# A change to a kernel

A Trainium2 kernel in Tile for eight cores. Each change is traced through the code before it is run; then its result is given, and at the end why.

## The inputs

From the reference program:

~~~python
kernel_name = 'mk_macaron_d1_jaxref_r4_fe6fb5'
~~~

The reference program's inputs, by name, type and shape, before any split over the cores:

~~~text
L0_attn_u: bfloat16 [2, 1024, 512]
L0_attn_W_in: bfloat16 [2320, 512]
L0_attn_conv_w: bfloat16 [1280, 1, 4]
L0_attn_conv_b: bfloat16 [1280]
L0_attn_dt_bias: bfloat16 [16]
L0_attn_A_log: bfloat16 [16]
L0_attn_D: bfloat16 [16]
L0_attn_norm_w: bfloat16 [1024]
L0_attn_W_out: bfloat16 [512, 1024]
L0_ffn_W_router: bfloat16 [512, 8]
L0_ffn_We_gate: bfloat16 [8, 512, 352]
L0_ffn_We_up: bfloat16 [8, 512, 352]
L0_ffn_We_down: bfloat16 [8, 352, 512]
L0_ffn_Ws_gate: bfloat16 [512, 704]
L0_ffn_Ws_up: bfloat16 [512, 704]
L0_ffn_Ws_down: bfloat16 [704, 512]
~~~

## The kernel

This version passes the check below. Parts that the changes do not touch are left out, as marked.

~~~python
import contextlib
import numpy as np
import ml_dtypes
import concourse.bass as bass
import concourse.tile as tile
from concourse import mybir
from concourse.replica_groups import get_cc_xor_peer_info
F32 = mybir.dt.float32
BF = mybir.dt.bfloat16
I32 = mybir.dt.int32
AF = mybir.ActivationFunctionType
OP = mybir.AluOpType
AX = mybir.AxisListType
NE, DE, DS, D = 8, 352, 704, 512
HALO = 4
CAP = 96
EC = 3
T1 = 256 + HALO
GROUPS = [list(range(8))]
def input_shard_spec():
    return {}
def kernel(tc, ins, outs):
    nc = tc.nc
    out = outs[0]
    u = ins["L0_attn_u"][:, :, :].rearrange("b s d -> (b s) d")
    W_in, W_out = ins["L0_attn_W_in"], ins["L0_attn_W_out"]
    P = 128
    i = np.arange(P)
    eye_d = nc.inline_tensor(np.eye(P).astype(ml_dtypes.bfloat16), name="eye")
    NH = NE * HALO
    cst = np.zeros((P, NH + 3 * P), np.float32)
    cst[CAP:CAP + HALO, 0:NH] = np.tile(np.eye(HALO), (1, NE))
    cst[:, NH:NH + CAP] = i[None, :CAP] + 1.0
    cst[:, NH + CAP:NH + 128] = 1000.0
    cst[:, NH + 128:NH + 256] = (i[:, None] > i[None, :])
    cst[:, NH + 256:NH + 384] = (i[:, None] <= i[None, :])
    cst_d = nc.inline_tensor(cst.astype(ml_dtypes.bfloat16), name="cst")
    msk = np.zeros((8 * P, 6), np.float32)
    for r in range(8):
        q = r % 4
        msk[r * P:(r + 1) * P, 0] = 0.0 if q == 0 else 1.0
        for k in range(3):
            msk[r * P:(r + 1) * P, 1 + k] = 1.0 if k < q else 0.0
        msk[r * P:(r + 1) * P, 4] = i < 64
        msk[r * P:(r + 1) * P, 5] = i >= 64
    msk_d = nc.inline_tensor(msk, name="msk")
    pid = nc.partition_id()
    with tc.sbuf_pool(name="w", bufs=1) as W, \
            tc.sbuf_pool(name="a", bufs=1) as A, \
            tc.psum_pool(name="ps", bufs=4) as PS:
        def wk(shape, dt=F32):
            return PS.tile(shape, dt, tag="wk", name="wk")
        def acc(shape, dt=F32):
            return PS.tile(shape, dt, tag="acc", name="acc")
        def warm(n):
            pw_ = wk([P, P])
            for _ in range(n):
                tc.keep_in_program_order(nc.tensor.matmul(pw_[:], lhsT=ident, rhs=ident, start=True, stop=True))
        stage = contextlib.ExitStack()
        L2 = stage.enter_context(tc.sbuf_pool(name="l2", bufs=1))
        f1s = contextlib.ExitStack()
        F1 = f1s.enter_context(tc.sbuf_pool(name="f1", bufs=1))
        H1 = f1s.enter_context(tc.sbuf_pool(name="h1", bufs=3))
        wr = W.tile([P, 4, NE], BF, name="wr")
        x_h = F1.tile([P, D], BF, name="x_h")
        nc.vector.memset(x_h[:], 0.0)
        x_m = F1.tile([P, 2, D], BF, name="x_m")
        id_t = W.tile([P, 3 * P], BF, name="id_t")
        cb_t = W.tile([P, NH + 5 * P], BF, name="cb_t")
        nc.scalar.dma_start(out=id_t[:, 0:P], in_=eye_d[:, :])
        nc.scalar.dma_start(out=cb_t[:, 0:NH + 3 * P], in_=cst_d[:, :])
        for c in range(2):
            nc.sync.dma_start(out=x_m[:, c, :], in_=u[bass.ds(pid * 256 + c * P, P), :])
        nc.sync.dma_start(out=x_h[0:HALO, :], in_=u[bass.ds((pid * 256 + 2048 - HALO) % 2048, HALO), :])
        nc.sync.dma_start(out=wr[:], in_=ins["L0_ffn_W_router"][:, :].rearrange("(k p) e -> p k e", p=P))
        ident, ident0, ident2 = id_t[:, 0:P], id_t[:, 0:2 * P], id_t[:, 2 * P:]
        hslot, slots = cb_t[0:CAP + HALO, 0:NH], cb_t[:, NH:NH + CAP + HALO]
        sgt, tri, trio = (cb_t[:, NH + a0 * P:NH + a1 * P] for a0, a1 in ((1, 2), (2, 3), (2, 4)))
        ones, onesd = cb_t[:, NH + 3 * P:NH + 4 * P], cb_t[:, NH + 4 * P:]
        nc.gpsimd.memset(ones, 1.0)
        nc.gpsimd.memset(onesd, 1.0 / D)
        nc.gpsimd.memset(id_t[:, P:2 * P], 0.0)
        nc.gpsimd.tensor_scalar_mul(ident2, ident, 2.0)
        sg = W.tile([P, 4, 6 * P], BF, name="sg")
        su = W.tile([P, 4, 6 * P], BF, name="su")
        sd = W.tile([P, 6, D], BF, name="sd")
        eg = W.tile([P, 4, NE * DE + 32], BF, name="eg")
        eu = W.tile([P, 4, NE * DE + 32], BF, name="eu")
        ed = W.tile([P, NE * EC, D], BF, name="ed")
        nc.vector.memset(eg[:, :, NE * DE:], 0.0)
        nc.gpsimd.memset(sg[:, :, DS:], 0.0)
        nc.gpsimd.memset(su[:, :, DS:], 0.0)
        nc.gpsimd.memset(sd[64:, 5, :], 0.0)
        nc.vector.memset(eu[:, :, NE * DE:], 0.0)
        wsg = ins["L0_ffn_Ws_gate"][:, :].rearrange("(k p) h -> p k h", p=P)
        wsu = ins["L0_ffn_Ws_up"][:, :].rearrange("(k p) h -> p k h", p=P)
        for a0, a1 in ((0, 256), (256, DS)):
            nc.sync.dma_start(out=sg[:, :, a0:a1], in_=wsg[:, :, a0:a1])
            nc.sync.dma_start(out=su[:, :, a0:a1], in_=wsu[:, :, a0:a1])
        wsd = ins["L0_ffn_Ws_down"]
        nc.sync.dma_start(out=sd[:, 0:5, :], in_=wsd[0:640, :].rearrange("(m p) d -> p m d", p=P))
        nc.sync.dma_start(out=sd[0:64, 5, :], in_=wsd[640:704, :])
        weg, weu = ins["L0_ffn_We_gate"], ins["L0_ffn_We_up"]
        wed = ins["L0_ffn_We_down"]
        winT = W.tile([P, 4, 2320], BF, name="winT")
        woT = W.tile([P, 8, D], BF, name="woT")
        mk = W.tile([P, 6], F32, name="mk")
        cw = W.tile([P, 10, 4], BF, name="cw")
        cbias = W.tile([P, 10], BF, name="cbias")
        nw = W.tile([P, 8], BF, name="nw")
        hp = W.tile([1, 48], BF, name="hp")
        for e in range(NE):
            nc.sync.dma_start(out=eg[:, :, e * DE:(e + 1) * DE], in_=weg[e].rearrange("(k p) h -> p k h", p=P))
            nc.sync.dma_start(out=eu[:, :, e * DE:(e + 1) * DE], in_=weu[e].rearrange("(k p) h -> p k h", p=P))
            nc.sync.dma_start(out=ed[:, e * EC:e * EC + 2, :], in_=wed[e, 0:256, :].rearrange("(m p) d -> p m d", p=P))
            nc.sync.dma_start(out=ed[0:96, e * EC + 2, :], in_=wed[e, 256:352, :])
            if e == 1:
                nc.sync.dma_start(out=mk[:], in_=msk_d[bass.ds(pid * P, P), :])
                nc.sync.dma_start(out=cw[:], in_=ins["L0_attn_conv_w"][:, :, :].rearrange("(k p) o t -> p k (o t)", p=P))
                nc.sync.dma_start(out=cbias[:], in_=ins["L0_attn_conv_b"][:].rearrange("(k p) -> p k", p=P))
                nc.sync.dma_start(out=nw[:], in_=ins["L0_attn_norm_w"][:].rearrange("(k p) -> p k", p=P))
                for j, nm in enumerate(("L0_attn_dt_bias", "L0_attn_A_log", "L0_attn_D")):
                    nc.sync.dma_start(out=hp[:, j * 16:(j + 1) * 16], in_=ins[nm][:].rearrange("(o k) -> o k", o=1))
        for r0, r1 in ((1024, 2320), (0, 1024)):
            nc.sync.dma_start_transpose(out=winT[:, :, r0:r1], in_=W_in[r0:r1, :])
        nc.sync.dma_start_transpose(out=woT[:], in_=W_out[:, :])
        cs = W.tile([P, NE], F32, name="cs")
        nhalf = W.tile([P, 4], F32, name="nhalf")
        nc.vector.memset(nhalf[:], -0.5)
        phase = {"load": None, "acts": []}
        def nosync(later, earlier):
            tc.add_manual_dep(later.ins, earlier.ins.name,
                              mybir.DependencyInfo(mybir.DependencyClass.NoSync, mybir.DependencyReason.DATA), reason="table set")
        def tset(name):
            ld = nc.scalar.preload_act_table_set(name)
            for a_ in phase["acts"]:
                nosync(ld, a_)
            phase["load"], phase["acts"] = ld, []
        def act(*args, **kw):
            a_ = nc.scalar.activation(*args, **kw)
            nosync(a_, phase["load"])
            phase["acts"].append(a_)
            return a_
        SILU, EXPS = "silu_and_others", "natural_log_exp_and_others"
        tset(SILU)
        def rsqrt_pow(dst, src, n):
            return nc.gpsimd.tensor_tensor(dst, src, nhalf[:src.shape[0], :n], OP.pow)
        def route(F, lg, n, tag, cmb, mask=None, half=None):
            top = F.tile([P, n, 8], F32, name="top_" + tag)
            sel = F.tile([P, n, NE], F32, name="sel_" + tag)
            two = F.tile([P, n, 8], F32, name="two_" + tag)
            nc.vector.memset(two[:], -3.0e38)
            for j in range(n):
                nc.vector.max(top[:, j, :], lg[:, j, :])
            ex = F.tile([P, n, NE], F32, name="ex_" + tag)
            nc.vector.tensor_tensor(ex[:], lg[:], top[:, :, 0:1].to_broadcast([P, n, NE]), OP.subtract)
            th = F.tile([P, n, NE], F32, name="th_" + tag)
            if half is None:
                act(th[:], ex[:], AF.Tanh, scale=0.5)
            for j in range(0 if half is None else n):
                act(th[:, j, :], ex[:, j, :], AF.Tanh, scale=half[:, j:j + 1])
            yield
            nc.vector.tensor_copy(two[:, :, 0:2], top[:, :, 0:2])
            for j in range(n):
                nc.vector.match_replace(sel[:, j, :], two[:, j, :], lg[:, j, :], -3.0e38)
            nc.vector.tensor_tensor(sel[:], sel[:], lg[:], OP.not_equal)
            if mask is not None:
                nc.vector.tensor_copy(mask[:], sel[:, 0:2, :])
            yield
            nc.vector.tensor_scalar(ex[:], th[:], -1.0, 1.0, OP.mult, OP.add)
            nc.vector.reciprocal(ex[:], ex[:])
            nc.vector.scalar_tensor_tensor(ex[:], th[:], 1.0, ex[:], OP.add, OP.mult)
            sm = F.tile([P, n], F32, name="sm_" + tag)
            nc.vector.tensor_reduce(sm[:], ex[:], AX.X, OP.add)
            yield
            nc.vector.reciprocal(sm[:], sm[:])
            nc.vector.tensor_tensor(sel[:], sel[:], ex[:], OP.mult)
            nl = cmb.shape[3]
            wb = sm[:, :].unsqueeze(2).to_broadcast([P, n, NE])
            if nl == 1:
                nc.vector.tensor_tensor(cmb[:, :, :, 0], sel[:], wb, OP.mult)
            else:
                nc.vector.tensor_tensor(sel[:], sel[:], wb, OP.mult)
                nc.vector.tensor_copy(cmb[:, :, :, 0], sel[:])
                nc.vector.tensor_tensor(cmb[:, :, :, 1], sel[:], cmb[:, :, :, 0], OP.subtract)
            yield
        hselw = W.tile([HALO, CAP + HALO], BF, name="hselw")
        nc.vector.memset(hselw[:], 0.0)
        nc.vector.tensor_copy(hselw[:, CAP:], ident[:HALO, :HALO])
        hsel = hselw[:]
        class Moe:
            def __init__(self, F, H, halo, xn, xT, cmb, sdt, tag, nb=3):
                self.nb = nb
                self.F, self.H, self.halo, self.xn, self.xT, self.cmb, self.sdt = F, H, halo, xn, xT, cmb, sdt
                self.w = w = CAP + halo
                self.msk = F.tile([P, 2, NE], BF, name="msk" + tag)
                self.q = F.tile([P, 2, NE], BF, name="q" + tag)
                self.G = [F.tile([P, NE, w], BF, name=f"G{c}" + tag) for c in range(2)]
                self.S = F.tile([w, NE, halo + 256], BF, name="S" + tag)
                self.gate = F.tile([w, NE], F32, name="gate" + tag)
                self.xg = F.tile([P, 4, NE, w], BF, name="xg" + tag)
                self.m1 = F.tile([1, 1], F32, name="m1" + tag)
                self.flag = F.tile([1, 1], I32, name="flag" + tag)
                if halo:
                    for k in range(4):
                        nc.vector.tensor_copy(self.xg[:, k, :, CAP:], xT[:, k, 0:halo].unsqueeze(1).to_broadcast([P, NE, halo]))
                    nc.vector.tensor_copy(self.S[:, :, 0:halo], hslot.rearrange("p (e t) -> p e t", e=NE))
            def place(self):
                msk, w = self.msk, self.w
                pq = wk([P, 3, NE])
                nc.tensor.matmul(pq[:, 0, :], lhsT=tri, rhs=msk[:, 0, :], start=True, stop=True)
                nc.tensor.matmul(pq[:, 1, :], lhsT=ones, rhs=msk[:, 0, :], start=True, stop=False)
                nc.tensor.matmul(pq[:, 1, :], lhsT=tri, rhs=msk[:, 1, :], start=False, stop=True)
                for c in range(2):
                    nc.tensor.matmul(pq[:, 2, :], lhsT=ones, rhs=msk[:, c, :], start=c == 0, stop=c == 1)
                nc.vector.tensor_tensor(self.q[:], pq[:, 0:2, :], msk[:], OP.mult)
                self.hot(0)
                nc.vector.tensor_reduce(self.m1[:], pq[0:1, 2, :], AX.X, OP.max)
                nc.vector.tensor_scalar(self.flag[:], self.m1[:], float(CAP), None, OP.is_gt)
            def hot(self, hf):
                es, w = slice(4 * hf, 4 * hf + 4), self.w
                for c in range(2):
                    nc.vector.tensor_tensor(self.G[c][:, es], slots[:, :w].unsqueeze(1).to_broadcast([P, 4, w]),
                                            self.q[:, c, es].unsqueeze(2).to_broadcast([P, 4, w]), OP.is_equal)
            def gather(self, hf):
                es = slice(4 * hf, 4 * hf + 4)
                for k in range(4):
                    px_ = wk([P, 4, self.w])
                    for c in range(2):
                        nc.tensor.matmul(px_[:].rearrange("p e s -> p (e s)"), lhsT=self.xn[c][:, k * P:(k + 1) * P],
                                         rhs=self.G[c][:, es, :].rearrange("p e s -> p (e s)"), start=c == 0, stop=c == 1)
                    if k % 2:
                        nc.vector.tensor_copy(self.xg[:, k, es, 0:CAP], px_[:, :, 0:CAP])
                    else:
                        nc.scalar.copy(self.xg[:, k, es, 0:CAP], px_[:, :, 0:CAP])
                if hf == 0 and self.halo:
                    self.hot(1)
            def gates(self):
                nl = self.cmb.shape[3]
                pg_ = wk([self.w, NE, nl])
                if self.halo:
                    nc.tensor.matmul(pg_[:].rearrange("p e l -> p (e l)"), lhsT=hsel, rhs=self.cmb[:HALO, 2].rearrange("p e l -> p (e l)"),
                                     start=True, stop=False)
                for e in range(NE):
                    for c in range(2):
                        nc.tensor.matmul(pg_[:, e, :], lhsT=self.G[c][:, e, :], rhs=self.cmb[:, c, e, :],
                                         start=c == 0 and not self.halo, stop=c == 1 and (not self.halo or e == NE - 1))
                if nl == 1:
                    nc.vector.tensor_copy(self.gate[:], pg_[:, :, 0])
                else:
                    nc.vector.tensor_reduce(self.gate[:], pg_[:], AX.X, OP.add)
            def sT(self, hf):
                pt = wk([self.w, 4, 2, P], BF)
                for e in range(4):
                    for c in range(2):
                        nc.tensor.transpose(pt[:, e, c, :], self.G[c][:, 4 * hf + e, :], ident)
                nc.scalar.copy(self.S[:, 4 * hf:4 * hf + 4, self.halo:], pt[:].rearrange("p e c t -> p e (c t)"))
            def ups(self, e, exact):
# ... lines 259 to 264 left out
                s_ = self.H.tile([P, EC, self.w], self.sdt, tag="es", name="es")
                h_ = self.H.tile([P, EC, self.w], BF, tag="eh", name="eh")
# ... lines 267 to 270 left out
            def downs(self, e, h_):
                py = wk([self.w, D])
                for j in range(EC):
                    w_ = min(P, DE - j * P)
                    self.pin = nc.tensor.matmul(py[:], lhsT=h_[:w_, j, :], rhs=ed[:w_, e * EC + j, :], start=j == 0, stop=j == EC - 1)
                y_ = self.H.tile([self.w, D], BF, tag="ey", bufs=self.nb, name="ey")
                nc.scalar.mul(y_[:], py[:], self.gate[:, e:e + 1])
                return y_
            def overflow(self, add):
                F, H = self.F, self.H
                rv = nc.values_load(self.flag[:], min_val=0, max_val=1)
                with tc.If(rv != 0):
                    go = F.tile([P, 2, NE], F32, name="go")
                    gs = F.tile([P, 2, NE], F32, name="gs")
# ... lines 285 to 287 left out
                    with tc.For_i(0, NE, 1) as e:
                        ho = []
                        for j in range(EC):
# ... lines 291 to 296 left out
                            s_ = H.tile([P, 256], self.sdt, tag="os", bufs=1, name="os")
                            h_ = H.tile([P, 256], BF, tag=f"oh{j}", bufs=1, name="oh")
# ... lines 299 to 325 left out
                def prev():
                    ys[e] = self.downs(e, hs.pop(e))
                    scat(e - 2, ys.pop(e - 2))
                    scat(e - 1, ys.pop(e - 1))
                return prev, lambda: scat(e, ys.pop(e))
        chunks = []
        for m in range(6):
            w_ = P
            chunks.append((sg, su, m * P, w_, sd[:w_, m, :], []))
        for m in range(NE * EC):
            e, j = divmod(m, EC)
            w_ = min(P, DE - j * P)
            chunks.append((eg, eu, e * DE + j * P, w_, ed[:w_, m, :], [(0, w_, e)]))
        NCH = len(chunks)
        def ffn(H, xT, T, cbr, seq, down, hdt, late_ok=False, keep=False, depth=1):
            pend = []
            for item in seq:
                if callable(item):
                    item()
                    continue
                ci, (a0, a1) = item
                g_, u_, c0, w_, dw, segs = chunks[ci]
                n = a1 - a0
                pg, pu = wk([P, n]), wk([P, n])
                for k in range(4):
                    nc.tensor.matmul(pg[:w_, :], lhsT=g_[:, k, c0:c0 + w_], rhs=xT[:, k, a0:a1], start=k == 0, stop=k == 3)
                for k in range(4):
                    nc.tensor.matmul(pu[:w_, :], lhsT=u_[:, k, c0:c0 + w_], rhs=xT[:, k, a0:a1], start=k == 0, stop=k == 3)
                if late_ok and a0 == P:
                    h_ = H.tile([P, P], BF, tag=f"hl{ci}", bufs=1, name="s_")
                else:
                    h_ = H.tile([P, T], hdt if segs else BF, tag="s" if segs else "h2", name="s_")
                act(h_[:w_, :n], pg[:w_, :], AF.Silu)
                nc.vector.tensor_tensor(h_[:w_, :n], h_[:w_, :n], pu[:w_, :], OP.mult)
                if segs:
                    h2 = H.tile([P, T], BF, tag="h2", name="h2")
                    for p0, p1, e in reversed(segs):
                        nc.vector.tensor_tensor(h2[0:p1, :n], h_[0:p1, :n], cbr[0:p1, e, a0:a1], OP.mult)
                    h_ = h2
                pend.append((ci, h_, w_, dw, a0, a1))
                if len(pend) > depth:
                    down(*pend.pop(0))
            if keep:
                return lambda pin: [down(*p_, pin=pin) for p_ in pend]
            while pend:
                down(*pend.pop(0))
        t1 = [(HALO, P), (HALO + P, P), (0, HALO)]
        rows1 = [(x_m[:, 0, :], P), (x_m[:, 1, :], P), (x_h[:], P)]
        mv = F1.tile([P, 3, 2], F32, name="mv")
        rs = F1.tile([P, 3], F32, name="rs")
        xns = [F1.tile([P, D], BF, name=f"xn{j}") for j in range(3)]
        for js in ((0, 1), (2,)):
            for j in js:
                st = F1.tile([P, 6], F32, name=f"st{j}")
                b_ = nc.vector.bn_stats(st[:], rows1[j][0])
                if j == 2:
                    nosync(b_, rsA)
                nc.vector.bn_aggr(mv[:, j, :], st[:])
            sl = slice(js[0], js[-1] + 1)
            rsA = nc.vector.tensor_scalar_add(rs[:, sl], mv[:, sl, 1], 1e-5)
            rsqrt_pow(rs[:, sl], rs[:, sl], len(js))
            for j in js:
                nc.vector.tensor_scalar(xns[j][:], rows1[j][0], mv[:, j, 0:1], rs[:, j:j + 1], OP.subtract, OP.mult)
        xrT = F1.tile([P, 4, T1], BF, name="xrT")
        xT = F1.tile([P, 4, T1], BF, name="xT")
        def tp(dst, rows, tiles, T, eng):
            for hf in range(2):
                pt = wk([P, 2, T], BF)
                for kk in range(2):
                    k = hf * 2 + kk
                    for ap, (c0, n) in zip(rows, tiles):
                        nc.tensor.transpose(pt[:, kk, c0:c0 + n], ap[:, k * P:(k + 1) * P], ident[:, :n])
                if eng[hf] == "v":
                    nc.vector.tensor_copy(dst[:, 2 * hf:2 * hf + 2, :], pt[:])
                else:
                    nc.scalar.copy(dst[:, 2 * hf:2 * hf + 2, :], pt[:])
        nA = HALO + P
        poA = [acc([P, 2, nA]) for _ in range(2)]
        poB = acc([P, 4, P])
        zrow = F1.tile([1, 512], BF, name="zrow")
        nc.vector.memset(zrow[:], 0.0)
        for p_ in (poA[0][:], poA[1][:], poB[:]):
            n_ = p_.shape[1] * p_.shape[2]
            nc.tensor.matmul(p_.rearrange("p a b -> p (a b)"), lhsT=ones[0:1, :], rhs=zrow[:, :n_], start=True, stop=False)
        tp(xrT, [ap for ap, _ in rows1], t1, T1, "aa")
        warm(15)
        tp(xT, xns, t1, T1, "va")
        warm(6)
        pl = wk([P, 4, NE])
        for j, (c0, r) in enumerate(t1):
            for k in range(4):
                nc.tensor.matmul(pl[:r, j, :], lhsT=xrT[:, k, c0:c0 + r], rhs=wr[:, k, :], start=k == 0, stop=k == 3)
        for k in range(4):
            nc.tensor.matmul(pl[:, 3, :], lhsT=ones, rhs=wr[:, k, :], start=k == 0, stop=k == 3)
        cmb1 = F1.tile([P, 3, NE, 2], BF, name="cmb1")
        moe1 = Moe(F1, H1, HALO, xns, xT, cmb1, F32, "1", NE)
        def router1():
            lg = F1.tile([P, 3, NE], F32, name="lg1")
            nc.vector.memset(lg[:], 0.0)
            nc.vector.tensor_copy(cs[:], pl[:, 3, :])
            nm = F1.tile([P, 3], F32, name="nm")
            nc.vector.tensor_scalar_mul(nm[:], mv[:, :, 0], -1.0)
            for j, (c0, r) in enumerate(t1):
                nc.vector.scalar_tensor_tensor(lg[:r, j, :], cs[:r], nm[:r, j:j + 1], pl[:r, j, :], OP.mult, OP.add)
            yield
            nc.vector.tensor_tensor(lg[:], lg[:], rs[:, :].unsqueeze(2).to_broadcast([P, 3, NE]), OP.mult)
            rt = route(F1, lg, 3, "1", cmb1, moe1.msk)
            next(rt)
            yield
            next(rt)
            moe1.place()
            yield
            for _ in rt:
                pass
            yield
            moe1.gather(0)
            yield
        hpb = W.tile([P, 48], F32, name="hpb")
        Dcol = W.tile([P, 1, 8], F32, name="Dcol")
        cwf = W.tile([P, 10, 4], F32, name="cwf")
        cbf = W.tile([P, 10], F32, name="cbf")
        nwf = W.tile([P, 8], F32, name="nwf")
        identf = W.tile([P, P], F32, name="identf")
        nc.gpsimd.tensor_copy(identf[:], ident)
        dg = W.tile([P, 10, 4, P], BF, name="dg")
        dD = W.tile([P, 8, P], BF, name="dD")
        def to_cols(dst, src):
            v = src.rearrange("p k (j two) -> p k j two", two=2)
            nc.vector.tensor_scalar_mul(dst, v[:, :, :, 0], mk[:, 4:5])
            return nc.vector.scalar_tensor_tensor(dst, v[:, :, :, 1], mk[:, 5:6], dst, OP.mult, OP.add)
        def setup():
            php = wk([P, 48])
            nc.tensor.matmul(php[:], lhsT=ones[0:1, :], rhs=hp[:], start=True, stop=True)
            nc.vector.tensor_copy(hpb[:], php[:])
            to_cols(Dcol[:], hpb[:, 32:48].unsqueeze(1))
            nc.gpsimd.tensor_copy(cwf[:], cw[:])
            nc.gpsimd.tensor_copy(cbf[:], cbias[:])
            nc.gpsimd.tensor_copy(nwf[:], nw[:])
            for k in (8, 0, 1, 2, 3, 4, 5, 6, 7, 9):
                for t in range(4):
                    nc.gpsimd.tensor_scalar_mul(dg[:, k, t, :], ident, cwf[:, k, t:t + 1])
        nm3 = A.tile([P, 2], F32, name="nm3")
        st3 = A.tile([P, 2, 6], F32, name="st3")
        mv3 = A.tile([P, 2, 2], F32, name="mv3")
        rs3 = A.tile([P, 2], F32, name="rs3")
        scB, dnB = {}, {}
        laterB = []
        def down1(ci, h_, w_, dw, a0, a1, pin=None):
            for k in range(4):
                lw_ = dw[:, k * P:(k + 1) * P]
                if a0 == 0:
                    m_ = nc.tensor.matmul(poA[k // 2][:, k % 2, :], lhsT=lw_, rhs=h_[:w_, 0:nA], start=False, stop=False)
                    if pin is not None:
                        nosync(m_, pin)
                if a1 == T1:
                    m_ = nc.tensor.matmul(poB[:, k, :], lhsT=lw_, rhs=h_[:w_, nA - a0:T1 - a0], start=False, stop=ci == 5 and k == 3)
                    if ci == 5 and k == 3:
                        nosync(m_, scB[0])
                        nosync(m_, dnB[0])
                    dnB[0] = m_
                if ci == 0:
                    kx = slice(k * P, (k + 1) * P)
                    nc.tensor.matmul(poA[k // 2][:, k % 2, HALO:], lhsT=x_m[:, 0, kx], rhs=ident2, start=False, stop=False)
                    nc.tensor.matmul(poA[k // 2][:, k % 2, 0:HALO], lhsT=x_h[:, kx], rhs=ident2[:, :HALO], start=False, stop=False)
                    nc.tensor.matmul(poB[:, k, :], lhsT=x_m[:, 1, kx], rhs=ident2, start=False, stop=False)
        r1 = router1()
        def step(g):
            return lambda: next(g, None)
        def scat1(e, y_):
            for k in range(4):
                m_ = nc.tensor.matmul(poA[k // 2][:, k % 2, :], lhsT=y_[:, k * P:(k + 1) * P], rhs=moe1.S[:, e, 0:nA], start=False,
                                      stop=e == NE - 1 and k % 2 == 1)
                if k == 0:
                    nosync(m_, moe1.pin)
            laterB.append((e, y_))
        def scat1_b(n):
            for _ in range(n):
                e, y_ = laterB.pop(0)
                for k in range(4):
                    scB[0] = nc.tensor.matmul(poB[:, k, :], lhsT=y_[:, k * P:(k + 1) * P], rhs=moe1.S[:, e, nA:T1], start=False, stop=False)
        def over1(c, py, go):
            yo = H1.tile([P, D], F32, tag="yo", bufs=1, name="yo")
            nc.vector.tensor_scalar_mul(yo[:], py[:], go)
            for k in range(4):
                dst = poA[k // 2][:, k % 2, HALO:] if c == 0 else poB[:, k, :]
                nc.tensor.matmul(dst, lhsT=yo[:, k * P:(k + 1) * P], rhs=identf[:], start=False, stop=False)
        x1HL = L2.tile([P, 2, 4, T1], BF, name="x1HL", tag="x1HL")
        xcs = L2.tile([P, 2, 4, T1], BF, name="xcs", tag="xcs")
        xn2T = L2.tile([P, 4, T1], BF, name="xn2T", tag="xn2T")
        x1T, x1lo = x1HL[:, 0], x1HL[:, 1]
        def ln2_part(b):
            c0, n = (0, nA) if b == 0 else (nA, P)
            src = [poA[0][:], poA[1][:]] if b == 0 else [poB[:, 0:2, :], poB[:, 2:4, :]]
            cl = slice(c0, c0 + n)
            if b == 0:
                nc.vector.tensor_scalar_mul(x1T[:, 0:2, cl], src[0], 0.5)
                nc.scalar.mul(x1T[:, 2:4, cl], src[1], 0.5)
            else:
                nc.scalar.mul(x1T[:, :, cl], poB[:], 0.5)
            pm = wk([P, n])
            for k in range(4):
                nc.tensor.matmul(pm[:], lhsT=onesd, rhs=x1T[:, k, cl], start=k == 0, stop=k == 3)
            yield
            for hf in range(2):
                ks = slice(2 * hf, 2 * hf + 2)
                nc.vector.tensor_tensor(xcs[:, 0, ks, cl], x1T[:, ks, cl], pm[:].unsqueeze(1).to_broadcast([P, 2, n]), OP.subtract)
                nc.scalar.square(xcs[:, 1, ks, cl], xcs[:, 0, ks, cl])
            yield
            pv = wk([P, 2])
            grp = [(0, HALO + b * P, P)] + ([(1, 0, HALO)] if b == 0 else [])
            for j, t0, r in grp:
                for k in range(4):
                    nc.tensor.matmul(pv[:r, j:j + 1], lhsT=xcs[:, 1, k, t0:t0 + r], rhs=onesd[:, 0:1], start=k == 0, stop=k == 3)
            rv = L2.tile([P, 2], F32, name=f"rv{b}")
            if b == 0:
                nc.vector.memset(rv[:], 1.0)
            for j, t0, r in grp:
                nc.vector.tensor_scalar_add(rv[:r, j:j + 1], pv[:r, j:j + 1], 1e-5)
            ng = len(grp)
            pw = rsqrt_pow(rv[:, :ng], rv[:, :ng], ng)
            if b == 0:
                nc.vector.tensor_scalar_mul(rv[:, 1:2], rv[:, 1:2], mk[:, 0:1])
            yield
            pr = wk([P, n])
            for j, t0, r in grp:
                nc.tensor.matmul(pr[:, t0 - c0:t0 - c0 + r], lhsT=rv[:r, j:j + 1].to_broadcast([r, P]), rhs=identf[:r, :r],
                                 start=True, stop=True)
            xo = nc.vector.tensor_tensor(xn2T[:, :, cl], xcs[:, 0, :, cl], pr[:].unsqueeze(1).to_broadcast([P, 4, n]), OP.mult)
            yield pw, xo
            for hf in range(2):
                ks = slice(2 * hf, 2 * hf + 2)
                s_ = src[hf][:, :, HALO:] if b == 0 else src[hf]
                m_ = slice(HALO + b * P, HALO + (b + 1) * P)
                nc.vector.scalar_tensor_tensor(x1lo[:, ks, m_], s_, 0.5, x1T[:, ks, m_], OP.mult, OP.subtract)
        LATE1 = 3
        seq1 = []
        for ci in range(6):
            seq1 += [(ci, (0, T1 if ci < LATE1 else nA)), step(r1)]
        gA, gB = ln2_part(0), ln2_part(1)
        first1 = ffn(H1, xT, T1, None, seq1, down1, F32, keep=True, depth=2)
        for _ in r1:
            pass
        moe1.overflow(over1)
        prev, last1 = moe1.run(scat1, True, first1, setup)
        tail = [(ci, (nA, T1)) for ci in range(LATE1, 6)]
        ffn(H1, xT, T1, None, [prev, tail[0], last1, step(gA), lambda: scat1_b(3), tail[1], step(gA), lambda: scat1_b(3), step(gA),
                             lambda: scat1_b(2), tail[2], step(gA)], down1, F32)
        f1s.close()
        mbs = contextlib.ExitStack()
        MB = mbs.enter_context(tc.sbuf_pool(name="mb", bufs=1, reuse_waits="tile"))
        tset(EXPS)
        Aneg = MB.tile([P, 16], F32, name="Aneg")
        act(Aneg[:], hpb[:, 16:32], AF.Exp)
        dts = MB.tile([P, 2, 16], F32, name="dts")
        a_bf = MB.tile([P, 2, 16], BF, name="a_bf")
        al = [MB.tile([P, 16, P], BF, name=f"al{c}", tag=f"al{c}") for c in range(2)]
        def dt_part(c):
            pdt = wk([P, 16])
            for k in range(4):
                nc.tensor.matmul(pdt[:], lhsT=xn2T[:, k, HALO + c * P:HALO + (c + 1) * P], rhs=winT[:, k, 2304:2320],
                                 start=k == 0, stop=k == 3)
            dtr = MB.tile([P, 16], F32, name=f"dtr{c}")
            d_ = nc.vector.tensor_tensor(dtr[:], pdt[:], hpb[:, 0:16], OP.add)
            ab = MB.tile([P, 16], F32, name=f"ab{c}")
            nc.scalar.activation(ab[:], dtr[:], AF.Abs)
            act(ab[:], ab[:], AF.Exp, scale=-1.0)
            act(ab[:], ab[:], AF.Ln, bias=1.0)
            nc.vector.scalar_tensor_tensor(dts[:, c, :], dtr[:], 0.0, ab[:], OP.max, OP.add)
            nc.vector.scalar_tensor_tensor(a_bf[:, c, :], dts[:, c, :], -1.0, Aneg[:], OP.mult, OP.mult)
            return d_
        def al_part(c):
            for hs, eng in ((slice(0, 8), nc.gpsimd), (slice(8, 16), nc.gpsimd if c else nc.vector)):
                o_ = eng.tensor_tensor(al[c][:, hs], sgt.unsqueeze(1).to_broadcast([P, 8, P]),
                                  a_bf[:, c, hs].unsqueeze(2).to_broadcast([P, 8, P]), OP.mult)
                if c == 0:
                    nosync(o_, dtr1 if hs.start else powB)
                if hs.start == 0:
                    p_ = o_
            return p_
        xbc = MB.tile([P, 10, T1], BF, name="xbc", tag="xbc")
# ... lines 606 to 619 left out
        L = MB.tile([P, 2, 16, P], BF, name="L")
        ET = [MB.tile([P, 8, P], BF, name=f"ET{c}") for c in range(2)]
        def decay_l(c, q):
            pL = wk([P, 4, P])
            for hh in range(4):
                nc.tensor.matmul(pL[:, hh, :], lhsT=al[c][:, q * 4 + hh, :], rhs=tri, start=True, stop=True)
            act(L[:, c, q * 4:(q + 1) * 4, :], pL[:], AF.Exp)
        def decay_e(c, g):
            pE = wk([P, 4, P])
            for h in range(8 * g, 8 * g + 8):
                nc.tensor.matmul(pE[64 * (h % 2):64 * (h % 2) + 64, (h // 2) % 4, :], lhsT=a_bf[:, c, h:h + 1].to_broadcast([P, 64]),
                                 rhs=tri, start=True, stop=True)
            act(ET[c][:, 4 * g:4 * g + 4, :], pE[:], AF.Exp)
        def decay(c):
            for q in range(4):
                decay_l(c, q)
            for g in range(2):
                decay_e(c, g)
# ... lines 638 to 657 left out
        every = [MB.tile([P, 8, 4, P], BF, name=f"every{g}") for g in range(2)]
        evt = MB.tile([P, 8, 16], F32, name="evt")
        pay = [MB.tile([P, 4, P], BF, name=f"pay{g}") for g in range(2)]
# ... lines 661 to 664 left out
        tot = MB.tile([P, 16], F32, name="tot")
        tc_ = nc.vector.tensor_copy(tot[:], psm[:, 4, :])
        al1_ = al_part(1)
        for j in range(8):
            nosync(nc.gpsimd.tensor_scalar_mul(dD[:, j, :], ident, Dcol[:, 0, j:j + 1]), al1_)
        ces = contextlib.ExitStack()
        cc = ces.enter_context(tc.collective(replica_groups=GROUPS, shared_outs=[every[0][:], every[1][:], evt[:]], sems=3))
        for sig in cc.barrier_signals:
            tc.add_manual_dep(sig, al0_.ins.name,
                              mybir.DependencyInfo(mybir.DependencyClass.NoSync, mybir.DependencyReason.DATA), reason="queue")
        inc0 = cc.remote_dma_broadcast_einops(evt[:], tot[:], remote_sem=cc.sems[0], repeat="R p f -> S p R f")
        wt = MB.tile([P, 4, 16], F32, name="wt")
        act(wt[:], psm[:, 0:4, :], AF.Exp)
        nc.vector.tensor_tensor(wt[:, 0:2, :], wt[:, 0:2, :], dts[:], OP.mult)
        dec0 = MB.tile([P, 1, 8], F32, name="dec0")
        for _ in range(2):
            next(iB)
        with tc.issue_after(tc_.ins):
            for k in range(8):
                nc.vector.tensor_scalar_mul(woT[:, k, :], woT[:, k, :], nwf[:, k:k + 1])
        with tc.issue_after(xnB.ins):
            next(gA, None)
            next(gB, None)
        OFF = HALO - 3
        xsT = MB.tile([P, 8, 256], BF, name="xsT", tag="xsT")
        BT = MB.tile([P, 256], BF, name="BT")
        CT = MB.tile([P, 256], BF, name="CT")
        Bt = MB.tile([P, 2, P], BF, name="Bt")
        Xd = MB.tile([P, 2, 1024], BF, name="Xd", tag="Xd")
        XS = MB.tile([P, 2, 1024], BF, name="XS", tag="XS")
        X0 = MB.tile([P, 1024], BF, name="X0", tag="X0")
        def bc16(ap):
            return ap.unsqueeze(2).to_broadcast([P, 16, 64])
        def hv(ap):
            return ap.rearrange("p (h q) -> p h q", h=16)
        tset(SILU)
        def conv(k, dst):
            pb = wk([P, 256])
            for t in range(4):
                nc.tensor.matmul(pb[:], lhsT=dg[:, k, t, :], rhs=xbc[:, k, OFF + t:OFF + t + 256], start=t == 0, stop=t == 3)
            act(dst, pb[:], AF.Silu, bias=cbf[:, k:k + 1])
        conv(8, BT[:])
        to_cols(dec0[:], wt[:, 3:4, :])
        def h8(ap):
            return ap.rearrange("p (h q) -> p h q", h=8)
        def b8(ap, g):
            return ap[:, 8 * g:8 * g + 8].unsqueeze(2).to_broadcast([P, 8, 64])
        incs, pxt = [], []
        def bt_rows():
            pt = wk([P, 2, P], BF)
            for c in range(2):
                nc.tensor.transpose(pt[:, c, :], BT[:, c * P:(c + 1) * P], ident)
            nc.vector.tensor_copy(Bt[:], pt[:])
        def state(g):
            pS = wk([P, 4, P])
            for jj in range(4):
                j = g * 4 + jj
                for c in range(2):
                    nc.tensor.matmul(pS[:, jj, :], lhsT=XS[:, c, j * P:(j + 1) * P], rhs=Bt[:, c, :], start=c == 0, stop=c == 1)
            nc.scalar.copy(pay[g][:], pS[:])
            incs.append(cc.remote_dma_broadcast_einops(every[g][:].rearrange("p r j n -> p r (j n)"),
                                                       pay[g][:].rearrange("p j n -> p (j n)"),
                                                       remote_sem=cc.sems[1 + g], repeat="R p f -> S p R f"))
        for g in range(2):
# ... lines 729 to 735 left out
            for c in range(2):
                for jj in range(4):
                    nc.tensor.transpose(pt[:, c, jj, :], xsT[:, 4 * g + jj, c * P:(c + 1) * P], ident)
            for c in range(2):
                xs_ = nc.vector.tensor_tensor(h8(XS[:, c, gs]), h8(pt[:, c].rearrange("p j q -> p (j q)")), b8(wt[:, c], g), OP.mult)
                if g:
                    nosync(xs_, lw_)
            if g == 0:
                cc.wait_inc(cc.sems[0], inc0, acquire=[evt[:]])
                base = pid // 4 * 4
                tl = MB.tile([P, 2, 16], F32, name="tl")
                nc.vector.tensor_copy(tl[:], evt[:, bass.ds(base + 1, 2), :])
                lws = MB.tile([P, 3, 16], F32, name="lws")
# ... lines 749 to 751 left out
                ws = MB.tile([P, 3, 16], F32, name="ws")
# ... lines 753 to 757 left out
                wcol = MB.tile([P, 3, 8], F32, name="wcol")
# ... lines 759 to 763 left out
        def xd(c):
            for g in range(2):
                gs = slice(512 * g, 512 * (g + 1))
                xd_ = nc.vector.tensor_tensor(h8(Xd[:, c, gs]), h8(pxt[g][:, c].rearrange("p j q -> p (j q)")), b8(dts[:, c], g), OP.mult)
                nosync(xd_, xs_)
        def mm_(c):
            for q in range(2):
                qs = slice(q * 8, (q + 1) * 8)
                nc.vector.tensor_tensor(L[:, c, qs, :], L[:, c, qs, :], G[:, c, :].unsqueeze(1).to_broadcast([P, 8, P]), OP.mult)
# ... lines 773 to 775 left out
        xd(0)
        X0_ = nc.gpsimd.tensor_tensor(hv(X0[:]), hv(Xd[:, 0, :]), bc16(wt[:, 2, :]), OP.mult)
        dg01 = MB.tile([P, 8, 2, P], BF, name="dg01", tag="al0")
        dg2 = MB.tile([P, 8, 1, P], BF, name="dg2")
        dgs = [dg01[:, :, 0], dg01[:, :, 1], dg2[:, :, 0]]
        for j in range(8):
            for k in range(3):
                if k == 2:
                    d_ = nc.gpsimd.tensor_scalar_mul(dgs[k][:, j, :], ident, wcol[:, k, j:j + 1])
                    if j >= 3:
                        nosync(d_, X0_)
                elif k == 1 and j % 2:
                    nc.scalar.mul(dgs[k][:, j, :], ident, wcol[:, k, j:j + 1])
                else:
                    nc.vector.tensor_scalar_mul(dgs[k][:, j, :], ident, wcol[:, k, j:j + 1])
        G = MB.tile([P, 2, P], BF, name="G")
        pG = wk([P, 2, P])
# ... lines 793 to 797 left out
        zsT = L2.tile([P, 8, 256], BF, name="zsT", tag="x1z")
# ... lines 799 to 806 left out
        S0 = MB.tile([P, 1024], BF, name="S0", tag="S0")
# ... lines 808 to 815 left out
        ydT = MB.tile([P, 2, 8, P], BF, name="ydT", tag="XS")
        EzT = ET
        def ydiag(c):
            cs_ = slice(c * P, (c + 1) * P)
            for g in range(2):
# ... lines 821 to 823 left out
                for jj in range(4):
# ... lines 825 to 830 left out
                    if c == 1:
                        f_ = nc.tensor.matmul(py[:, jj, :], lhsT=ident, rhs=yo[:, j, :], start=False, stop=False)
                    ms.append(f_)
                for jj in range(4):
# ... lines 835 to 842 left out
        def ez(c, eng=nc.vector):
            eng.tensor_tensor(EzT[c][:], ET[c][:], zsT[:, :, c * P:(c + 1) * P], OP.mult)
        x1 = L2.tile([P, 2, D], F32, name="x1", tag="xcs")
        def x1_rows(c):
            pt = wk([P, 4, P])
            for k in range(4):
                for hl in range(2):
                    nc.tensor.matmul(pt[:, k, :], lhsT=x1HL[:, hl, k, HALO + c * P:HALO + (c + 1) * P], rhs=ident,
                                     start=hl == 0, stop=hl == 1)
            x_ = nc.scalar.copy(x1[:, c, :], pt[:].rearrange("p k d -> p (k d)"))
            nosync(x_, sq_[c])
        ydiag(0)
        ez(0, nc.gpsimd)
        yo = MB.tile([P, 8, P], BF, name="yo", tag="X0")
        for g in range(2):
# ... lines 858 to 860 left out
            nc.vector.tensor_tensor(yo[:, 4 * g:4 * g + 4, :], pyo[:], ET[1][:, 4 * g:4 * g + 4, :], OP.mult)
        nc.gpsimd.tensor_tensor(ET[1][:], ET[1][:], dec0[:, 0, :].unsqueeze(2).to_broadcast([P, 8, P]), OP.mult)
        ez(1, nc.gpsimd)
        Sin = MB.tile([P, 1024], BF, name="Sin", tag="S0")
        for g in range(2):
# ... lines 866 to 872 left out
        rr = MB.tile([P, 2], F32, name="rr")
        sq_ = {}
        def mix(c):
            cs_ = slice(c * P, (c + 1) * P)
            yq = MB.tile([P, 2, 8, P], BF, name=f"yq{c}", tag="xbc" if c == 0 else "Xd")
# ... lines 878 to 887 left out
        def proj(c, yq):
            px = acc([P, 512])
            pss = wk([P, 1])
            for k in range(8):
                nc.tensor.matmul(px[:], lhsT=yq[:, 0, k, :], rhs=woT[:, k, :], start=k == 0, stop=k == 7)
                if k == 5:
                    for j in range(8):
                        nc.tensor.matmul(pss[:], lhsT=yq[:, 1, j, :], rhs=ones[:, 0:1], start=j == 0, stop=j == 7)
            r_ = nc.vector.tensor_scalar(rr[:, c:c + 1], pss[:], 1.0 / 1024, 1e-5, OP.mult, OP.add)
            rsqrt_pow(rr[:, c:c + 1], rr[:, c:c + 1], 1)
            return r_, nc.vector.scalar_tensor_tensor(x2[:, c, :], px[:], rr[:, c:c + 1], x1[:, c, :], OP.mult, OP.add)
        def ln3_a(c):
            nc.vector.bn_stats(st3[:, c, :], x2[:, c, :])
            nc.vector.bn_aggr(mv3[:, c, :], st3[:, c, :])
            b_ = nc.vector.tensor_scalar_add(rs3[:, c:c + 1], mv3[:, c, 1:2], 1e-5)
            rsqrt_pow(rs3[:, c:c + 1], rs3[:, c:c + 1], 1)
            return b_
# ... lines 905 to 908 left out
        x2 = L2.tile([P, 2, D], F32, name="x2", tag="x1z")
        proj(0, yq0)
        x1_rows(1)
        x3 = L2.tile([P, 2, 1024], BF, name="x3", tag="x1HL")
        xT3 = x3[:, 0].rearrange("p (k t) -> p k t", k=4)
        xn3 = [x3[:, 1, c * D:(c + 1) * D] for c in range(2)]
        x2hl = [L2.tile([P, 2, D], BF, name="x2hl0", tag="xn2T")]
        def norm3(c):
            return nc.vector.tensor_scalar(xn3[c], x2[:, c, :], mv3[:, c, 0:1], rs3[:, c:c + 1], OP.subtract, OP.mult)
        lo_ = {}
        def hilo(c, b_):
            nc.scalar.copy(x2hl[c][:, 0, :], x2[:, c, :])
            nosync(nc.vector.tensor_scalar_mul(nm3[:, c:c + 1], mv3[:, c, 0:1], -1.0), b_)
            lo_[c] = nc.vector.tensor_tensor(x2hl[c][:, 1, :], x2[:, c, :], x2hl[c][:, 0, :], OP.subtract)
            nosync(lo_[c], b_)
# ... lines 924 to 934 left out
        xr3 = F2.tile([P, 2, 2, 4, P], BF, name="xr3")
        x2hl.append(F2.tile([P, 2, D], BF, name="x2hl1"))
        rsh = F2.tile([P, 2], F32, name="rsh")
        lg2 = F2.tile([P, 2, NE], F32, name="lg2")
        def raw(c):
            for hl in range(2):
                pt = wk([P, 4, P], BF)
                for k in range(4):
                    nc.tensor.transpose(pt[:, k, :], x2hl[c][:, hl, k * P:(k + 1) * P], ident)
                (nc.vector.tensor_copy if hl else nc.scalar.copy)(xr3[:, c, hl], pt[:])
        def logits(c):
            pl = wk([P, NE])
            for hl in range(2):
                for k in range(4):
                    nc.tensor.matmul(pl[:], lhsT=xr3[:, c, hl, k, :], rhs=wr[:, k, :], start=hl == 0 and k == 0, stop=hl == 1 and k == 3)
            nc.vector.scalar_tensor_tensor(lg2[:, c, :], cs[:], nm3[:, c:c + 1], pl[:], OP.mult, OP.add)
        def t3(dst, row, c, eng):
            pt = wk([P, 4, P], BF)
            for k in range(4):
                nc.tensor.transpose(pt[:, k, :], row[:, k * P:(k + 1) * P], ident)
            if eng == "v":
                nc.vector.tensor_copy(dst[:, :, c * P:(c + 1) * P], pt[:])
            else:
                nc.scalar.copy(dst[:, :, c * P:(c + 1) * P], pt[:])
        def ln3_b(c):
            if c:
                nosync(norm3(c), lo_[c])
            t3(xT3, xn3[c], c, "a")
            nc.vector.tensor_scalar_mul(rsh[:, c:c + 1], rs3[:, c:c + 1], 0.5)
        cmb2 = F2.tile([P, 2, NE, 1], BF, name="cmb2")
# ... lines 965 to 984 left out
        def scat2(e, y_):
            nosync(nc.tensor.matmul(pf0[:], lhsT=moe2.S[:, e, 0:P], rhs=y_[:], start=False, stop=e == NE - 1), moe2.pin)
            later.append((e, y_))
        def scat2_b():
            for e, y_ in later:
                for v in range(2):
                    sc_last[v] = nc.tensor.matmul(pf1[v][:], lhsT=moe2.S[:, e, P:256], rhs=y_[:, v * 256:(v + 1) * 256], start=False, stop=False)
            later.clear()
        goh = F2.tile([P, 1], F32, name="goh")
        def over2(c, py, go):
            nc.vector.tensor_scalar_mul(goh[:], go, 0.5)
            nc.vector.scalar_tensor_tensor(x2[:, c, :], py[:], goh[:], x2[:, c, :], OP.mult, OP.add)
# ... lines 997 to 1000 left out
        def down_half(v, ci, hc, w_, dw):
            m_ = nc.tensor.matmul(pf1[v][:], lhsT=hc, rhs=dw[:, v * 256:(v + 1) * 256], start=ci == 0, stop=ci == 5)
            if v in dn_last:
                nosync(m_, dn_last[v])
            dn_last[v] = m_
            if ci == 5:
                nosync(m_, sc_last[v])
        def down2(ci, h_, w_, dw, a0, a1, pin=None):
            if a0 == 0:
                m_ = nc.tensor.matmul(pf0[:], lhsT=h_[:w_, 0:P], rhs=dw, start=ci == 0, stop=False)
                if pin is not None:
                    nosync(m_, pin)
            if a1 == 256:
                args = (ci, h_[:w_, P - a0:256 - a0], w_, dw)
                down_half(0, *args)
                if ci >= LATE:
                    late.append(args)
                else:
                    down_half(1, *args)
# ... lines 1020 to 1024 left out
        fin0 = F2.tile([P, D], BF, name="fin0")
        fin1 = [F2.tile([P, 256], BF, name=f"fin1{v}") for v in range(2)]
        all0 = F2.tile([P, 8, D], BF, name="all0")
        all1 = [F2.tile([P, 8, 256], BF, name=f"all1{v}") for v in range(2)]
        ov = out[:, :, :].rearrange("b s d -> (b s) d").rearrange("(r c p) d -> c p r d", c=2, p=P)
        LATE = 1
        c0_, c1_ = (0, P), (P, 256)
        seq2 = [(0, c0_), (1, c0_), step(r2), step(r2), (2, c0_), (3, c0_), step(r2), (4, c0_), (0, c1_), step(r2), (5, c0_), step(r2)]
        with tc.collective(replica_groups=GROUPS, shared_outs=[all0[:], all1[0][:], all1[1][:]], sems=3) as cc:
# ... lines 1034 to 1039 left out
            def last():
                last2()
                nc.vector.scalar_tensor_tensor(fin0[:], pf0[:], 0.5, x2[:, 0, :], OP.mult, OP.add)
# ... lines 1043 to 1048 left out
            for arm in tc.SwitchCoreId([mybir.EngineType.Pool, mybir.EngineType.SP], n=256):
                rank = arm.logical % 8
                if rank == 0:
                    cc.wait_entry_barrier(synchronizes=[all0[:]])
                    for n_, (fin, al_, o_) in enumerate(parts):
                        nc.sync.dma_start(out=o_[:, 0, :], in_=fin[:])
                        cc.wait_inc(cc.sems[n_], 4 * 8 + 3 * 16, acquire=[al_[:]])
                        nc.sync.dma_start(out=o_[:, 1:8, :], in_=al_[:, 1:8, :])
                else:
                    peer = get_cc_xor_peer_info(arm.logical, rank, node_id_4=arm.node_id_4)
# ... lines 1059 to 1063 left out
~~~

## The check

Each version is built for the chip and then run in the instruction-level simulator with its race detector on. The run must end, and the outputs must be finite and agree with the reference within bounds. A version can fail by a data race, a semaphore race, a deadlock, NaN or inf, wrong values, a read of memory that it has not written, or a refusal by the build. The simulator fills memory that was never written with NaN and refuses most reads of bytes that still belong to an earlier tile. Tile gives a tile its slot at its first write; tiles of one tag take their slots in the order in which the code first writes them, while other ready work may be reordered; a deadlock over slots is found when the kernel is built.

## Change 1, to the kernel above

~~~diff
--- before.py
+++ after.py
@@ -105,9 +105,8 @@
         winT = W.tile([P, 4, 2320], BF, name="winT")
         woT = W.tile([P, 8, D], BF, name="woT")
         mk = W.tile([P, 6], F32, name="mk")
-        cw = W.tile([P, 10, 4], BF, name="cw")
-        cbias = W.tile([P, 10], BF, name="cbias")
-        nw = W.tile([P, 8], BF, name="nw")
+        cw = W.tile([10, 4 * P], BF, name="cw")
+        cbn = W.tile([18, P], BF, name="cbn")
         hp = W.tile([1, 48], BF, name="hp")
         for e in range(NE):
             nc.sync.dma_start(out=eg[:, :, e * DE:(e + 1) * DE], in_=weg[e].rearrange("(k p) h -> p k h", p=P))
@@ -116,9 +115,9 @@
             nc.sync.dma_start(out=ed[0:96, e * EC + 2, :], in_=wed[e, 256:352, :])
             if e == 1:
                 nc.sync.dma_start(out=mk[:], in_=msk_d[bass.ds(pid * P, P), :])
-                nc.sync.dma_start(out=cw[:], in_=ins["L0_attn_conv_w"][:, :, :].rearrange("(k p) o t -> p k (o t)", p=P))
-                nc.sync.dma_start(out=cbias[:], in_=ins["L0_attn_conv_b"][:].rearrange("(k p) -> p k", p=P))
-                nc.sync.dma_start(out=nw[:], in_=ins["L0_attn_norm_w"][:].rearrange("(k p) -> p k", p=P))
+                nc.sync.dma_start(out=cw[:], in_=ins["L0_attn_conv_w"][:, :, :].rearrange("(k p) o t -> k (p o t)", p=P))
+                nc.sync.dma_start(out=cbn[0:10, :], in_=ins["L0_attn_conv_b"][:].rearrange("(k p) -> k p", p=P))
+                nc.sync.dma_start(out=cbn[10:18, :], in_=ins["L0_attn_norm_w"][:].rearrange("(k p) -> k p", p=P))
                 for j, nm in enumerate(("L0_attn_dt_bias", "L0_attn_A_log", "L0_attn_D")):
                     nc.sync.dma_start(out=hp[:, j * 16:(j + 1) * 16], in_=ins[nm][:].rearrange("(o k) -> o k", o=1))
         for r0, r1 in ((1024, 2320), (0, 1024)):
@@ -458,9 +457,13 @@
             nc.tensor.matmul(php[:], lhsT=ones[0:1, :], rhs=hp[:], start=True, stop=True)
             nc.vector.tensor_copy(hpb[:], php[:])
             to_cols(Dcol[:], hpb[:, 32:48].unsqueeze(1))
-            nc.gpsimd.tensor_copy(cwf[:], cw[:])
-            nc.gpsimd.tensor_copy(cbf[:], cbias[:])
-            nc.gpsimd.tensor_copy(nwf[:], nw[:])
+            pc = wk([P, 58], BF)
+            nc.tensor.transpose(pc[:, 40:58], cbn[:], ident[0:18, 0:18])
+            for t in range(4):
+                nc.tensor.transpose(pc[:, t * 10:(t + 1) * 10], cw[:].rearrange("k (p t) -> k t p", t=4)[:, t, :], ident[0:10, 0:10])
+            nc.vector.tensor_copy(cwf[:], pc[:, 0:40].rearrange("p (t k) -> p k t", t=4))
+            nc.vector.tensor_copy(cbf[:], pc[:, 40:50])
+            nc.vector.tensor_copy(nwf[:], pc[:, 50:58])
             for k in (8, 0, 1, 2, 3, 4, 5, 6, 7, 9):
                 for t in range(4):
                     nc.gpsimd.tensor_scalar_mul(dg[:, k, t, :], ident, cwf[:, k, t:t + 1])
~~~

### Trace

1. The hunks, in order.
 - Hunk 1: pool `W` (bufs=1, open for the whole kernel) loses `cw` [128,10,4], `cbias` [128,10] and `nw` [128,8]. It gains `cw` [10,512] and `cbn` [18,128], all bf16.
 - Hunk 2: the three SP loads under `e == 1` now fill `cw`, `cbn[0:10]` and `cbn[10:18]` with contiguous rows.
 - Hunk 3: in `setup`, three Pool copies go. A PSUM tile `pc` [128,58] bf16 of tag "wk", five PE transposes and three Vector copies into `cwf`, `cbf` and `nwf` come in.

2. Loads. `"(k p) o t -> k (p o t)"` on a [1280,1,4] source has p stride 4, o stride 4 with size 1, and t stride 1, so each k row is one run of 512 elements. Element (k, p, t) lands at `cw[k, 4p+t]`. `conv_b` gives 10 rows and `norm_w` gives 8 rows of 128. 10+8=18, so every row of `cbn` is written before `cbn[:]` is read. The destination dtype is still bf16, so no cast appears on the SP queue. DMA may start at partition 10.

3. Transposes. `pc[:, 40:58]` takes `cbn[:]` [18,128] with `ident[0:18, 0:18]`, giving [128,18]. For t=0 the input is `cw` elements 0,4,...,508, giving `pc[:, 0:10]`. For t=1 the output is 10:20, and for t=3 it is 30:40. Do two-slot writes spoil anything? The Trainium skill's PSUM page says that a 2-byte transpose writes pairs as one 4-byte word, and that unit-step runs of even length on 4-byte starts come out right. The starts are bytes 80, 0, 20, 40 and 60, all multiples of 4, and the lengths are 18 and 10, both even. Neighbouring outputs stay intact. Each transpose clears the bank's bits but not its data, and nothing accumulates in `pc`. All inputs start at partition 0, so all five use the same row position in the array.

4. Copies out. `pc[:, 0:40].rearrange("p (t k) -> p k t", t=4)` reads slot 10t+k into `cwf[:, k, t]`, which is `conv_w[k*128+p, 0, t]`, as before. Check k=8, t=3: slot 38 was written by the t=3 transpose, column 8. `pc[:, 40:50]` is the bias and `pc[:, 50:58]` is the norm weight. Vector may read bf16 from PSUM at element alignment, there is one PSUM input per instruction, and the outputs are fp32 in SBUF. Pool then reads only SBUF (`cwf`), so no illegal operand appears.

5. Ordering and slots. `php` is copied by Vector before `pc` is first written in code order, and `pc` is released after its three copies, all traced inside `setup`. The transposes wait for loads that depend on nothing in the compute. The exact call point lies in `run`, which is partly left out, so its other live "wk" tiles are not judged here. The printed lines contain no slot cycle.

6. Space. Does the growth fit? An SBUF tile of 10 or 18 partitions still takes its free bytes on all 128, so `cw` goes from 80 to 1024 bytes per partition. `cbias`+`nw` (20+16) become `cbn` 256. With each tile rounded to 32 B, the old three take 96+32+32=160 and the new two take 1280, a growth of 1120. A rough total comes close to the limit, so it is added up.

7. Pool `W` before the change, bytes per partition, rounded to 32:
 - `wr` 64, `id_t` 768, `cb_t` 1344: 2176.
 - `sg`, `su`, `sd` 6144 each: 20608.
 - `eg`, `eu` 22784 each: 66176. `ed` 24576: 90752.
 - `winT` 18560, `woT` 8192: 117504.
 - `mk` 32, `cw` 96, `cbias` 32, `nw` 32, `hp` 96: 117792.
 - `cs` 32, `nhalf` 32, `hselw` 224: 118080.
 - `hpb` 192, `Dcol` 32, `cwf` 160, `cbf` 64, `nwf` 32, `identf` 512: 119072.
 - `dg` 10240, `dD` 2048: 131360. After the change: 132480.

 Pool `A`: 32+64+32+32=160. Pool `L2`: "x1HL" 4160, "xcs" 4160, "xn2T" 2080, `rv0` and `rv1` 64, "x1z" 4096: 14560. The three together take 147200 after the change (146080 before).

8. Pool `MB`, opened after `f1s.close()`, printed tiles only:
 - `Aneg` 64, `dts` 128, `a_bf` 64, `al0`+`al1` 8192, `dtr`/`ab` 256: 8704.
 - "xbc" 5216, `L` 8192, `ET` 4096: 26208.
 - `every` 16384, `evt` 512, `pay` 2048, `tot` 64, `wt` 256, `dec0` 32: 45504.
 - "xsT" 4096, `BT`, `CT`, `Bt` 1536, "Xd" 4096, "XS" 4096, "X0" 2048: 61376.
 - `tl` 128, `lws` 192, `ws` 192, `wcol` 96, `dg2` 2048, `G` 512, "S0" 2048, `rr` 32: 66624.

 The reuses `dg01` (al0), `ydT` (XS), `yo` (X0), `Sin` (S0) and `yq0`/`yq1` (xbc, Xd) add nothing, as each fits its tag's size.

9. Totals. The Trainium skill's SBUF page gives 224 KiB active on trn2 minus 16 KiB of DMA-descriptor scratch, so about 208 KiB, or 212992 bytes. Before: 146080+66624=212704, which leaves 288. After: 147200+66624=213824, which is 832 over. Does the result hang on the 32-byte rounding? Without it, `W` is 131244, `A` 80, `L2` 14512 and `MB` 66584, so 212420 before and 213584 after. That is 592 over. Tiles in the left-out lines could only add to this.

10. Could the earlier phase hide the excess? `F1` and `H1` close before `MB` opens, while `W`, `A` and `L2` stay open through it (`L2` allocates `zsT`, `x1` and `x2` during or after the `MB` phase). `cw` and `cbn` sit in `W` with their own names as tags, so their space is not given back after `setup`. `F1` plus `H1` add up to roughly 46 KB on the printed lines, so the first phase fits and the second does not.

11. Weighing. The data path closes: layout, pairing in PSUM, dtypes, writers before readers. The riskiest new access, the strided read of `pc[:, 0:40]`, is closed by `pc[:, t * 10:(t + 1) * 10]`. The space sum does not close: a 1120-byte growth meets 288 spare bytes. The remaining doubt is the exact usable limit, which the page states as approximate. The forecast is that the build refuses the kernel for lack of SBUF space when `MB` is laid out.

Verdict before the run: the build refuses it (chance of passing: 13 in 100).

### Result

The version was refused by the build.

~~~text
ValueError: Not enough space for pool "mb" with 65.0625 kb per partition, max_allocated=0 in MemoryType.SB. There was 64.09375 kb per partition left
Pool allocated at kernel.py:660
~~~

## Trying a fix

Steps 6 to 10 found this. The message needs 65.0625 kb (step 8's 66624 bytes) against 64.09375 kb left (65632): 992 short. `cw` and `cbn` are needed only until `setup`, so moving them to `F1`, closed before `MB`, returns 1280 bytes.

~~~diff
--- before.py
+++ after.py
@@ -106,6 +106,6 @@
         woT = W.tile([P, 8, D], BF, name="woT")
         mk = W.tile([P, 6], F32, name="mk")
-        cw = W.tile([10, 4 * P], BF, name="cw")
-        cbn = W.tile([18, P], BF, name="cbn")
+        cw = F1.tile([10, 4 * P], BF, name="cw")
+        cbn = F1.tile([18, P], BF, name="cbn")
         hp = W.tile([1, 48], BF, name="hp")
         for e in range(NE):
~~~

`MB` gets 65632 + 1280 = 66912 bytes for its 66624, so 288 stay spare. In the first phase the sum is unchanged, because `F1` gains what `W` loses, and that phase sits well below the limit. `setup` is likely called inside `run` or `last1`, both before `f1s.close()`. `MB` tiles placed over the two now wait for the transposes. A fault hidden in the transposes or their slots is the remaining risk. Chance of passing: 88 in 100.

The patched version passed the check.

The run confirms that the patched version fits and that its outputs agree with the reference; it was not run on a chip. The patch cures the fault and keeps the contiguous loads and the transposes whole. Any `MB` tile placed on these bytes waits for their last reads. The forecast guessed at left-out lines for where `setup` is called.

## Why change 1 failed

The deciding rule is that a pool must fit beside the pools still open. It comes from the build's message; the sizes come from the code. Before the change, the narrow `cw`, `cbias` and `nw` took only 160 bytes of `W`, which left `MB` 128 bytes more than it needs.

On a chip. The build refuses this version, so no program exists and nothing reaches a chip.

The trace in hindsight. The forecast was right. Steps 6 to 9 decided it, and step 8's 66624 bytes for `MB` equals the message's figure exactly.

Step 9, "which leaves 288": the message and the 1120-byte growth give 128. Step 9, "which is 832 over": the shortage is 992. Step 11 repeats "288 spare bytes". The 160 bytes between the sums lie outside `MB`, in unprinted tiles or in a lower limit; no printed line tells which.

Step 10, "roughly 46 KB", holds for the printed `F1` and `H1` tiles. No tile of tag "s" counts among them, since the first phase runs only chunks 0 to 5, whose `segs` are empty, and so takes tag "h2".

The result settles the doubt whether the usable limit would let the growth through. It leaves the call point of `setup` inside `run`, left out in step 5, unseen. The pass of the patched version bears out the first-phase room of step 10 and found no fault in the transposes and copies of steps 3 and 4.

To carry over. When a change widens a staging tile to a few long rows, count its free bytes on all partitions and add them to every phase in which its pool is open, above all the fullest. Where a later phase needs the space, a tile read only in an early phase can come from a pool that closes with that phase.
